# First attention stage: reordered score units at the start of each head group, and earlier row-maximum work and its loads for the next group

A Trainium2 kernel in raw Bass, reviewed for correctness before it was run.

## The reference

~~~python
import numpy as np
import jax
import jax.numpy as jnp
def _softmax(x, axis=-1):
    return jax.nn.softmax(x, axis=axis)
def _gelu(x):
    return jax.nn.gelu(x, approximate=True)
def _silu(x):
    return jax.nn.silu(x)
def _sigmoid(x):
    return jax.nn.sigmoid(x)
def _layernorm(x, axis=-1, eps=1e-05):
    m = jnp.mean(x, axis=axis, keepdims=True)
    v = jnp.var(x, axis=axis, keepdims=True)
    return (x - m) / jnp.sqrt(v + eps)
def _scatter_add(tgt, idx, src, axis=0):
    return tgt.at[idx].add(src)
def _segment_sum(src, seg, n):
    return jax.ops.segment_sum(src, seg, n)
kernel_name = 'mk_lm_tower_d2_tok_ids1024_r4_a06ec1'
def setup_inputs(seed: int=0):
    np.random.seed(seed)
    _w = jnp.asarray
    def _rec_inputs():
        import jax
        import jax.numpy as jnp
        _rk = jax.random.key(seed)
        x = jax.random.randint(jax.random.fold_in(_rk, 1), (8, 1024), 0, 8000, jnp.int32)
        return x
    x = _rec_inputs()
    def _L0_tok_setup():
        import jax, jax.numpy as jnp
        import numpy as np
        VOCAB = 8000
        EMB = 256
        key = jax.random.key(seed)
        k1, k2 = jax.random.split(key)
        tokens = jax.random.randint(k1, (8, 1024), 0, VOCAB, dtype=jnp.int64 if jax.config.jax_enable_x64 else jnp.int32)
        W = jax.random.normal(k2, (EMB, VOCAB), dtype=jnp.float32) * (1.0 / np.sqrt(VOCAB))
        return {'tokens': tokens, 'W': W}
    _L0_tok_all = _L0_tok_setup()
    _L0_tok_in = {k: v for k, v in _L0_tok_all.items() if k in ('W',)}
    del _L0_tok_all
    def _L0_attn_setup():
        import jax, jax.numpy as jnp
        import numpy as np
        B, C, D, H = (2, 512, 256, 16)
        HE = D // H
        key = jax.random.key(seed)
        k1, k2, k3, k4, k5 = jax.random.split(key, 5)
        s = 0.02
        return {'x': jax.random.normal(k1, (B, C, D), dtype=jnp.float32), 'Wqkv': jax.random.normal(k2, (HE, 3 * HE), dtype=jnp.float32) * s, 'bqkv': jax.random.normal(k3, (3 * HE,), dtype=jnp.float32) * s, 'Wr': jax.random.normal(k4, (D, D), dtype=jnp.float32) * s, 'br': jax.random.normal(k5, (D,), dtype=jnp.float32) * s}
    _L0_attn_all = _L0_attn_setup()
    _L0_attn_in = {k: v for k, v in _L0_attn_all.items() if k in ('Wqkv', 'bqkv', 'Wr', 'br')}
    del _L0_attn_all
    def _L0_ffn_setup():
        import jax, jax.numpy as jnp
        import numpy as np
        LN_EPS = 1e-05
        def _layernorm(x, g, b):
            m = jnp.mean(x, axis=-1, keepdims=True)
            v = jnp.mean(jnp.square(x - m), axis=-1, keepdims=True)
            return (x - m) * jax.lax.rsqrt(v + LN_EPS) * g + b
        K_TOP = 2
        key = jax.random.key(seed)
        ks = jax.random.split(key, 4)
        B, N, D, E = (8, 512, 256, 4)
        s = 0.02
        return {'x': jax.random.normal(ks[0], (B, N, D), dtype=jnp.float32), 'gate_W': jax.random.normal(ks[1], (D, E), dtype=jnp.float32) * s, 'gate_b': jnp.zeros((E,), jnp.float32), 'W1': jax.random.normal(ks[2], (E, D, D), dtype=jnp.float32) * s, 'b1': jnp.zeros((E, D), jnp.float32), 'g1': jnp.ones((E, D), jnp.float32), 'be1': jnp.zeros((E, D), jnp.float32), 'W2': jax.random.normal(ks[3], (E, D, D), dtype=jnp.float32) * s, 'b2': jnp.zeros((E, D), jnp.float32), 'g2': jnp.ones((E, D), jnp.float32), 'be2': jnp.zeros((E, D), jnp.float32)}
    _L0_ffn_all = _L0_ffn_setup()
    _L0_ffn_in = {k: v for k, v in _L0_ffn_all.items() if k in ('gate_W', 'gate_b', 'W1', 'b1', 'g1', 'be1', 'W2', 'b2', 'g2', 'be2')}
    del _L0_ffn_all
    def _L1_attn_setup():
        import jax, jax.numpy as jnp
        import numpy as np
        N, M, B = (512, 512, 1)
        D, H, DQK, DV = (256, 16, 64, 64)
        OFFSET = 0
        PARAM_SCALE = 0.02
        def _sincos(n, m, offset, d_x_kv, dtype):
            r = jnp.arange(offset - (m - 1), offset + (n - 1) + 1, dtype=dtype)
            inv_freq = 1.0 / 10000.0 ** (jnp.arange(0.0, d_x_kv, 2.0, dtype=dtype) / d_x_kv)
            phases = r[:, None] * inv_freq[None, :]
            return jnp.concatenate([jnp.sin(phases), jnp.cos(phases)], axis=-1)
        key = jax.random.key(seed)
        ks = jax.random.split(key, 7)
        return {'x_q': jax.random.normal(ks[0], (N, B, D), jnp.float32), 'x_kv': jax.random.normal(ks[1], (M, B, D), jnp.float32), 'to_q': jax.random.normal(ks[2], (DQK, H, D), jnp.float32) * PARAM_SCALE, 'to_k': jax.random.normal(ks[3], (DQK, H, D), jnp.float32) * PARAM_SCALE, 'to_v': jax.random.normal(ks[4], (DV, H, D), jnp.float32) * PARAM_SCALE, 'to_out': jax.random.normal(ks[5], (D, DV, H), jnp.float32) * PARAM_SCALE, 'for_pos_enc': jax.random.normal(ks[6], (DQK, H, D), jnp.float32) * PARAM_SCALE}
    _L1_attn_all = _L1_attn_setup()
    _L1_attn_in = {k: v for k, v in _L1_attn_all.items() if k in ('x_kv', 'to_q', 'to_k', 'to_v', 'to_out', 'for_pos_enc')}
    del _L1_attn_all
    def _L1_ffn_setup():
        import jax, jax.numpy as jnp
        import numpy as np
        BLOCK = 16
        _GRID = jnp.array([0.0, 0.5, 1.0, 1.5, 2.0, 3.0, 4.0, 6.0], dtype=jnp.float32)
        _MID = jnp.array([0.25, 0.75, 1.25, 1.75, 2.5, 3.5, 5.0], dtype=jnp.float32)
        def fp4_quant_dequant(x):
            shape = x.shape
            xb = x.reshape(shape[:-1] + (shape[-1] // BLOCK, BLOCK))
            scale = jnp.max(jnp.abs(xb), axis=-1, keepdims=True) / 6.0
            scale = jnp.maximum(scale, jnp.float32(1e-12))
            xn = xb / scale
            idx = jnp.searchsorted(_MID, jnp.abs(xn))
            q = _GRID[idx] * jnp.sign(xn) * scale
            return q.reshape(shape)
        def fp4_linear(x, w):
            xq = fp4_quant_dequant(x)
            wq = fp4_quant_dequant(w)
            return jnp.einsum('bsk,nk->bsn', xq, wq)
        key = jax.random.key(seed)
        k1, k2, k3, k4 = jax.random.split(key, 4)
        H, I = (256, 704)
        x = jax.random.normal(k1, (4, 1024, H), dtype=jnp.float32)
        w_gate = jax.random.normal(k2, (I, H), dtype=jnp.float32) * 0.02
        w_up = jax.random.normal(k3, (I, H), dtype=jnp.float32) * 0.02
        w_down = jax.random.normal(k4, (H, I), dtype=jnp.float32) * 0.02
        return {'x': x, 'w_gate': w_gate, 'w_up': w_up, 'w_down': w_down}
    _L1_ffn_all = _L1_ffn_setup()
    _L1_ffn_in = {k: v for k, v in _L1_ffn_all.items() if k in ('w_gate', 'w_up', 'w_down')}
    del _L1_ffn_all
    return {'x': x, 'L0_tok_W': _L0_tok_in['W'], 'L0_attn_Wqkv': _L0_attn_in['Wqkv'], 'L0_attn_bqkv': _L0_attn_in['bqkv'], 'L0_attn_Wr': _L0_attn_in['Wr'], 'L0_attn_br': _L0_attn_in['br'], 'L0_ffn_gate_W': _L0_ffn_in['gate_W'], 'L0_ffn_gate_b': _L0_ffn_in['gate_b'], 'L0_ffn_W1': _L0_ffn_in['W1'], 'L0_ffn_b1': _L0_ffn_in['b1'], 'L0_ffn_g1': _L0_ffn_in['g1'], 'L0_ffn_be1': _L0_ffn_in['be1'], 'L0_ffn_W2': _L0_ffn_in['W2'], 'L0_ffn_b2': _L0_ffn_in['b2'], 'L0_ffn_g2': _L0_ffn_in['g2'], 'L0_ffn_be2': _L0_ffn_in['be2'], 'L1_attn_x_kv': _L1_attn_in['x_kv'], 'L1_attn_to_q': _L1_attn_in['to_q'], 'L1_attn_to_k': _L1_attn_in['to_k'], 'L1_attn_to_v': _L1_attn_in['to_v'], 'L1_attn_to_out': _L1_attn_in['to_out'], 'L1_attn_for_pos_enc': _L1_attn_in['for_pos_enc'], 'L1_ffn_w_gate': _L1_ffn_in['w_gate'], 'L1_ffn_w_up': _L1_ffn_in['w_up'], 'L1_ffn_w_down': _L1_ffn_in['w_down']}
def reference(x, L0_tok_W, L0_attn_Wqkv, L0_attn_bqkv, L0_attn_Wr, L0_attn_br, L0_ffn_gate_W, L0_ffn_gate_b, L0_ffn_W1, L0_ffn_b1, L0_ffn_g1, L0_ffn_be1, L0_ffn_W2, L0_ffn_b2, L0_ffn_g2, L0_ffn_be2, L1_attn_x_kv, L1_attn_to_q, L1_attn_to_k, L1_attn_to_v, L1_attn_to_out, L1_attn_for_pos_enc, L1_ffn_w_gate, L1_ffn_w_up, L1_ffn_w_down):
    import jax
    import jax.numpy as jnp
    def _L0_tok_ref(tokens, W):
        import jax, jax.numpy as jnp
        import numpy as np
        VOCAB = 8000
        EMB = 256
        return W.T[tokens]
    def _L0_attn_ref(x, Wqkv, bqkv, Wr, br):
        import jax, jax.numpy as jnp
        import numpy as np
        B, C, D, H = (2, 512, 256, 16)
        HE = D // H
        b, c, d = x.shape
        h, he = (H, HE)
        xh = x.reshape(b, c, h, he).transpose(0, 2, 1, 3)
        qkv = jnp.einsum('bhce,ef->bhcf', xh, Wqkv) + bqkv
        q, k, v = jnp.split(qkv, 3, axis=-1)
        att = jnp.einsum('bhqe,bhke->bhqk', q, k) / jnp.sqrt(jnp.float32(he))
        mask = jnp.tril(jnp.ones((c, c), dtype=att.dtype), k=-1)
        att = jax.nn.softmax(att * mask, axis=-1)
        out = jnp.einsum('bhqk,bhke->bhqe', att, v)
        out = out.transpose(0, 2, 1, 3).reshape(b, c, d)
        out = out @ Wr + br
        return out
    def _L0_ffn_ref(x, gate_W, gate_b, W1, b1, g1, be1, W2, b2, g2, be2):
        import jax, jax.numpy as jnp
        import numpy as np
        LN_EPS = 1e-05
        def _layernorm(x, g, b):
            m = jnp.mean(x, axis=-1, keepdims=True)
            v = jnp.mean(jnp.square(x - m), axis=-1, keepdims=True)
            return (x - m) * jax.lax.rsqrt(v + LN_EPS) * g + b
        K_TOP = 2
        B, N, D = x.shape
        BN = B * N
        xf = x.reshape(BN, D)
        gate_scores = xf @ gate_W + gate_b
        topk_scores, topk_idx = jax.lax.top_k(gate_scores, K_TOP)
        weights = jax.nn.softmax(topk_scores, axis=-1)
        def expert(w1, bb1, gg1, bbe1, w2, bb2, gg2, bbe2):
            h = jax.nn.relu(_layernorm(xf @ w1 + bb1, gg1, bbe1))
            return _layernorm(h @ w2 + bb2, gg2, bbe2)
        all_out = jax.vmap(expert)(W1, b1, g1, be1, W2, b2, g2, be2)
        exp_out = all_out[topk_idx, jnp.arange(BN)[:, None]]
        out = jnp.sum(weights[..., None] * exp_out, axis=1)
        return (out + xf).reshape(B, N, D)
    def _L1_attn_ref(x_q, x_kv, to_q, to_k, to_v, to_out, for_pos_enc):
        import jax, jax.numpy as jnp
        import numpy as np
        N, M, B = (512, 512, 1)
        D, H, DQK, DV = (256, 16, 64, 64)
        OFFSET = 0
        PARAM_SCALE = 0.02
        def _sincos(n, m, offset, d_x_kv, dtype):
            r = jnp.arange(offset - (m - 1), offset + (n - 1) + 1, dtype=dtype)
            inv_freq = 1.0 / 10000.0 ** (jnp.arange(0.0, d_x_kv, 2.0, dtype=dtype) / d_x_kv)
            phases = r[:, None] * inv_freq[None, :]
            return jnp.concatenate([jnp.sin(phases), jnp.cos(phases)], axis=-1)
        n, b, _ = x_q.shape
        m = x_kv.shape[0]
        q = jnp.einsum('dhb,nab->ndah', to_q, x_q)
        k = jnp.einsum('dhc,mac->mdah', to_k, x_kv)
        content = jnp.einsum('ndah,mdah->nmah', q, k)
        sincos = _sincos(n, m, OFFSET, x_kv.shape[-1], x_q.dtype)
        pe_rel = jnp.einsum('dhb,rb->rdh', for_pos_enc, sincos)
        pl_rel = jnp.einsum('ndah,rdh->nrah', q, pe_rel)
        idx = jnp.arange(n)[:, None] - jnp.arange(m)[None, :] + (m - 1)
        position = pl_rel[jnp.arange(n)[:, None], idx]
        logits = content + position
        mask = jnp.triu(jnp.ones((n, m), bool), 1 + OFFSET)
        logits = jnp.where(mask[:, :, None, None], -jnp.inf, logits)
        weights = jax.nn.softmax(logits, axis=1)
        v = jnp.einsum('chb,mab->mach', to_v, x_kv)
        ctx = jnp.einsum('nmah,mach->nach', weights, v)
        out = jnp.einsum('dch,nach->nad', to_out, ctx)
        return out
    def _L1_ffn_ref(x, w_gate, w_up, w_down):
        import jax, jax.numpy as jnp
        import numpy as np
        BLOCK = 16
        _GRID = jnp.array([0.0, 0.5, 1.0, 1.5, 2.0, 3.0, 4.0, 6.0], dtype=jnp.float32)
        _MID = jnp.array([0.25, 0.75, 1.25, 1.75, 2.5, 3.5, 5.0], dtype=jnp.float32)
        def fp4_quant_dequant(x):
            shape = x.shape
            xb = x.reshape(shape[:-1] + (shape[-1] // BLOCK, BLOCK))
            scale = jnp.max(jnp.abs(xb), axis=-1, keepdims=True) / 6.0
            scale = jnp.maximum(scale, jnp.float32(1e-12))
            xn = xb / scale
            idx = jnp.searchsorted(_MID, jnp.abs(xn))
            q = _GRID[idx] * jnp.sign(xn) * scale
            return q.reshape(shape)
        def fp4_linear(x, w):
            xq = fp4_quant_dequant(x)
            wq = fp4_quant_dequant(w)
            return jnp.einsum('bsk,nk->bsn', xq, wq)
        gate = fp4_linear(x, w_gate)
        y = fp4_linear(x, w_up)
        h = jax.nn.silu(gate) * y
        return fp4_linear(h, w_down)
    h = _L0_tok_ref(x, L0_tok_W)
    h = h + _L0_attn_ref(_layernorm(h, axis=-1), L0_attn_Wqkv, L0_attn_bqkv, L0_attn_Wr, L0_attn_br)
    h = h + _L0_ffn_ref(_layernorm(h, axis=-1), L0_ffn_gate_W, L0_ffn_gate_b, L0_ffn_W1, L0_ffn_b1, L0_ffn_g1, L0_ffn_be1, L0_ffn_W2, L0_ffn_b2, L0_ffn_g2, L0_ffn_be2)
    h = h + _L1_attn_ref(_layernorm(h, axis=-1), L1_attn_x_kv, L1_attn_to_q, L1_attn_to_k, L1_attn_to_v, L1_attn_to_out, L1_attn_for_pos_enc)
    h = h + _L1_ffn_ref(_layernorm(h, axis=-1), L1_ffn_w_gate, L1_ffn_w_up, L1_ffn_w_down)
    return h
_drawn_inputs = setup_inputs
def setup_inputs(seed=0):
    import zlib
    import numpy as np
    out = dict(_drawn_inputs(seed))
    spreads = {'L0_ffn_gate_b': (0.0, 0.1),
     'L0_ffn_b1': (0.0, 0.1),
     'L0_ffn_g1': (1.0, 0.2),
     'L0_ffn_be1': (0.0, 0.1),
     'L0_ffn_b2': (0.0, 0.1),
     'L0_ffn_g2': (1.0, 0.2),
     'L0_ffn_be2': (0.0, 0.1)}
    factors = {'L1_attn_for_pos_enc': 4.475, 'L1_ffn_w_gate': 2.766}
    for name, (base, spread) in spreads.items():
        noise = np.random.default_rng([zlib.crc32(name.encode()), seed]).standard_normal(out[name].shape)
        drawn = base * np.exp(spread * noise) if base else spread * noise
        out[name] = jnp.asarray(drawn.astype(out[name].dtype))
    for name, factor in factors.items():
        out[name] = (out[name] * factor).astype(out[name].dtype)
    return out
~~~

## The kernel before

This version passed the check below.

Parts that the change does not touch are left out, as marked.

~~~python
from contextlib import ExitStack
import numpy as np
import concourse.bass as bass
from concourse import mybir
F32 = mybir.dt.float32
BF16 = mybir.dt.bfloat16
I32 = mybir.dt.int32
U32 = mybir.dt.uint32
ALU = mybir.AluOpType
ACT = mybir.ActivationFunctionType
AX = mybir.AxisListType
P = 128
B, S, D = 8, 1024, 256
VOCAB = 8000
TOKENS = B * S
TILES = TOKENS // P
TPB = S // P
HEADS, HE = 16, 16
HALVES = 2 * B
HPG = 4
EPS = 1e-5
SOFT = 1.0 / float(np.sqrt(HE))
STACK = 96
ROWS = STACK + 2
PAIRS_MX = HPG // 2
HALF = P // 2
MAX_PLAN = [
    ([(7, 0, 4)], None, (slice(7, 8), slice(0, 4))),
    ([(7, 4, 4)], (3, 1), (slice(7, 8), slice(4, 8))),
    ([(6, 0, 4)], None, (slice(6, 7), slice(0, 4))),
    ([(5, 0, 4)], None, (slice(5, 6), slice(0, 4))),
    ([(4, 0, 4)], None, (slice(4, 5), slice(0, 4))),
    ([(3, 0, 4)], (3, 1), (slice(3, 4), slice(0, 4))),
    ([(5, 4, 2), (6, 4, 2)], (1, 1), (slice(5, 7), slice(4, 6))),
    ([(1, 0, 2), (2, 0, 2)], (1, 1), (slice(1, 3), slice(0, 2))),
    ([(0, 0, 1), (2, 2, 1), (4, 4, 1), (6, 6, 1)], (0, 4), (slice(0, 8, 2), slice(7, 8))),
]
MAX_BANKS = len(MAX_PLAN)
FUTURE = -2.0 ** 126
SCORE_BANKS, RING_BANKS = 2, 4
def score_units(kt, hh):
    if kt < TPB // 2:
        u = 2 * (HPG * kt + hh)
        return [(u, P * kt, 512), (u + 1, 512, S)]
    return [(TPB * HPG + HPG * (kt - TPB // 2) + hh, P * kt, S)]
STAGE = 2 * HPG * S
UNITS = TPB * HPG + TPB // 2 * HPG
assert UNITS % SCORE_BANKS == 0
def wait_apart(eng, *waits):
    values = [value if isinstance(value, int) else eng.to_reg(value) for _, value in waits]
    if not all(isinstance(value, int) for value in values):
        eng.wait_ge(waits[0][0], 1)
    for (sem, _), value in zip(waits, values):
        eng.wait_ge(sem, value)
AT = {
    0: {"LN_STATS": 1, "LN_NORM": 3, "XT": 6, "PV_COPY": 0, "TMP": 0, "PT": 5, "OT": 21, "WR": 22, "RSUM": 5, "SUF": 9, "QK": 8, "QK_STEP": 2, "MID_LAG": 2, "V": 12, "VG": 0, "LOAD": 11, "MX": 6, "MX_END": 29, "MX_CURVE": 1.2},
    1: {"PV_COPY": 0, "TMP": 0, "PT": 2, "WR": 1, "V": 8, "VG": 6, "LOAD": 6, "MX": 3, "MX_END": 28, "MX_CURVE": 1.2},
    "V_IN": 0, "WR_IN": 1,
}
ALONE = {"LN_STATS": 0, "LN_NORM": 1, "XT": 2, "QK": 8, "QK_STEP": 1, "MID_LAG": 1, "V": 12, "PV_COPY": 1, "TMP": 2, "PT": 5, "OT": 11,
         "WR": 14, "VG": 14, "LOAD": 14, "MX": 15, "MX_END": 31, "MX_CURVE": 1.0}
def window(gi, ot, wr, tail, prologue, v, scores, following, load_max=False):
    others = {}
    pos_of = AT[gi] if scores else ALONE
    def at(pos, *events):
        others.setdefault(min(pos, 31), []).extend(events)
    if prologue:
        at(pos_of["LN_STATS"], ("LN_STATS",))
        at(pos_of["LN_NORM"], ("LN_NORM",))
        at(pos_of["XT"], ("R", "XT", "act", 0), ("R", "XT", "act", 1))
    if tail:
        at(pos_of["PV_COPY"], ("PV", -1, 7), ("PV_COPY", -1))
        at(pos_of["TMP"], ("TMP", -1))
        at(pos_of["PT"], ("R", "PT", "dve", -1, 0), ("R", "PT", "dve", -1, 1), ("OM", -1))
    if ot:
        at(pos_of["OT"], ("R", "OT", "act", 0), ("R", "OT", "act", 1))
    if wr:
        for j in range(4):
            at(pos_of["WR"] + (j // 2 if scores else 0), ("R", "WR", "dve", j))
    if gi == 0 and scores:
        at(pos_of["RSUM"], ("RSUM",))
        at(pos_of["SUF"], ("R", "SUF", "dve", 0), ("R", "SUF", "dve", 1))
    if prologue:
        for n in range(4):
            at(pos_of["QK"] + n * pos_of["QK_STEP"], ("R", "QK", "act", n // 2, n % 2))
            at(pos_of["QK"] + n * pos_of["QK_STEP"] + pos_of["MID_LAG"], ("MID", n // 2, n % 2))
    if v:
        at(pos_of["V"], ("R", "V", "dve", 0), ("R", "V", "dve", 1))
    if following:
        at(pos_of["VG"], ("VG",))
        at(pos_of["LOAD"], ("LOAD",))
        if not scores:
            at(pos_of["LOAD"], *(("LOAD_FIRST", p) for p in range(PAIRS_MX)))
        uses = []
        for p in range(PAIRS_MX):
            for k in range(MAX_BANKS):
                uses.append([("R", "MX", "dve", 2 * p, k), ("R", "MX", "dve", 2 * p + 1, k)])
                if p and k == 3:
                    uses[-1] += [("R", "CT", "dve", p - 1)]
                if p and k == 4 and load_max:
                    uses[-1] += [("LOAD_MAX", p - 1)]
            uses[-1] += [("MAX_FINAL", p)]
        uses.append([("R", "CT", "dve", PAIRS_MX - 1), ("EQ",)] + ([("LOAD_MAX", PAIRS_MX - 1)] if load_max else []))
        lo, hi = pos_of["MX"], pos_of["MX_END"]
        for n, u in enumerate(uses):
            at(int(lo + (hi - lo) * (n / len(uses)) ** pos_of["MX_CURVE"]), *u)
    events = []
    for pos in range(32 if scores else max(others, default=-1) + 1):
        if scores:
            kt, h = divmod(pos, HPG)
            events.append(("S", kt, h))
            if h == HPG - 1 and kt >= 1:
                events.append(("PV", 0, kt - 1))
        events += others.pop(pos, [])
    return [(gi,) + e for e in events]
def number(events, start):
    out, (u, dve, act) = [], start
    for e in events:
        if e[1] == "R":
            dve, act = dve + (e[3] == "dve"), act + (e[3] == "act")
            out.append(e + ((u, dve if e[3] == "dve" else act),))
            u += 1
        else:
            out.append(e)
    return out, (u, dve, act)
def plan():
    v1, wr1 = bool(AT["V_IN"]), bool(AT["WR_IN"])
    sections = {
        "init": window(1, False, False, False, True, True, False, True, True),
        "first": window(0, False, False, False, True, not v1, True, True, True) + window(1, False, False, True, False, v1, True, True, True),
        "loop": window(0, True, not wr1, True, True, not v1, True, True, True) + window(1, False, wr1, True, False, v1, True, True, True),
        "last": window(0, True, not wr1, True, False, False, True, True) + window(1, False, wr1, True, False, False, True, False),
        "final": window(0, True, True, True, False, False, False, False),
    }
    out, at = {}, (0, 0, 0)
    for name in ("init", "first", "loop", "last", "final"):
        out[name], end = number(sections[name], at)
        per = tuple(b - a for a, b in zip(at, end))
# ... lines 139 to 142 left out
def attention_one(nc, dram, h, shared):
    plans = plan()
    with ExitStack() as ctx:
        def sb(name, shape, dt=F32):
            return ctx.enter_context(nc.sbuf_tensor(name, shape, dt))
        def sem(name):
            return ctx.enter_context(nc.semaphore(name))
# ... lines 150 to 187 left out
        O = sb("O", [P, TPB, P])
        OT = sb("OT", [P, S])
        scoresT = [ctx.enter_context(nc.psum_tensor(f"scoresT{i}", [P, 512], F32)) for i in range(SCORE_BANKS)]
        ring = [ctx.enter_context(nc.psum_tensor(f"ring{i}", [P, 512], F32)) for i in range(RING_BANKS)]
        pv = ctx.enter_context(nc.psum_tensor("pv", [P, S], F32))
# ... lines 193 to 206 left out
        WEIGHTS = 8 * 2 + 2 + 8
# ... lines 208 to 214 left out
        def use(section, *name):
            return [e for e in plans[section] if e[1] == "R" and (e[2],) + e[4:-1] == name][0]
        def read(eng, section, num, e):
            dve = e[3] == "dve"
            eng.wait_ge(read_dve if dve else read_act, num(e[-1][1], 1 if dve else 2))
        def read_before(eng, section, num, how=lambda eng, w: wait(eng, *w)):
            first = [e for e in plans[section] if e[1] == "R" and e[3] == "dve"][0]
            how(eng, (read_dve, num(first[-1][1] - 1, 1)))
        def bank_free(pe, section, num, e):
            uses = [x for x in plans[section] if x[1] == "R"]
            k = uses.index(e)
            if k >= RING_BANKS:
                read(pe, section, num, uses[k - RING_BANKS])
            elif e[-1][0] >= RING_BANKS:
                first = [x for x in uses if x[3] == "dve"][0]
                wait(pe, read_dve, num(first[-1][1] - RING_BANKS + k, 1))
        def sections(eng, run):
            run("init", -1, 0)
# ... lines 233 to 237 left out
        with nc.Block() as block:
            @block.sync
            def _(sp):
# ... lines 241 to 255 left out
                def run(section, hb, it):
                    num = numbers(section, it)
                    for e in plans[section]:
                        g, par = 2 * hb + e[0] + 1, (e[0] + 1) % 2
                        if e[1] == "LOAD":
                            if section == "loop":
                                wait_apart(sp, (parts_ok, 4 * (hb + 1 + e[0])), (st_ok, UNITS * (g - 1) + 2 * HPG))
                            else:
                                sp.wait_ge(parts_ok, 4 * (hb + 1 + e[0]))
                                wait(sp, st_ok, UNITS * (g - 1) + 2 * HPG)
                            for hh in range(HPG):
                                rows = slice(16 * (HPG * par + hh), 16 * (HPG * par + hh) + 16)
                                def put(stack, lo, n, src):
                                    sp.dma_start(stack[lo:lo + 16 * n, par, hh, :], src).then_inc(stack_in[hh // 2], 16)
                                put(Qs, 0, 3, parts[rows, 0, 0:3, :])
                                put(Ks, 0, 3, parts[rows, 1, 0:1, :].broadcast_to([16, 3, S]))
                                put(Qs, 48, 2, parts[rows, 0, 0:2, :])
                                put(Ks, 48, 2, parts[rows, 1, 1:2, :].broadcast_to([16, 2, S]))
                                put(Qs, 80, 1, parts[rows, 0, 0:1, :])
                                put(Ks, 80, 1, parts[rows, 1, 2:3, :])
                        elif e[1] in ("LOAD_FIRST", "LOAD_MAX"):
                            p, first = e[2], e[1] == "LOAD_FIRST"
                            if first:
                                wait_apart(sp, (parts_ok, 4 * (hb + 2)))
                            else:
                                wait_apart(sp, (parts_ok, 4 * (hb + 2)), (m_ok, PAIRS_MX * g + p + 1))
                            lo = 16 * (HPG * (par if first else 1 - par) + 2 * p)
                            rows = slice(lo, lo + 32)
                            for i in range(2):
                                sp.dma_start(Qm[i:P:2, p, :], parts[rows, 0, i:i + 1, :].broadcast_to([32, 2, S])).then_inc(max_in[p], 16)
                                sp.dma_start(Km[i:P:2, p, :], parts[rows, 1, 0:2, :]).then_inc(max_in[p], 16)
                        elif e[1] == "R" and e[2] == "CT":
                            read(sp, section, num, e)
                            for i in range(2):
                                sp.dma_start(Qs[STACK:ROWS, par, 2 * e[4] + i, :],
                                             ct[16 * i:16 * i + 16, par, e[4], :]).then_inc(shift_in[e[4]], 16)
                sections(sp, run)
                sp.wait_ge(st_ok, UNITS * 2 * HALVES)
                for dst, src in shared["ahead"]:
                    sp.dma_start(dst, src).then_inc(shared["ahead_in"], 16)
            @block.gpsimd
            def _(pool):
# ... lines 298 to 327 left out
                def run(section, hb, it):
                    num = numbers(section, it)
                    for e in plans[section]:
                        gi, kind = e[0], e[1]
                        G = 2 * hb + gi
                        if kind == "S":
                            kt, hh = e[2:]
                            n = 4 * kt + hh
                            wait_apart(pool, (exp_ok, UNITS * G + score_units(kt, hh)[0][0] + 1))
                            d = probs[:, n % 8, P * kt:P * kt + P]
                            nc.gpsimd.affine_select(out=d, in_=d, compare_op=ALU.is_gt, fill=0.0, base=0,
                                                    pattern=[[1, P]], channel_multiplier=-1).then_inc(mask_ok, 1)
                            if section == "first" and gi * 32 + n < TILES - TPB:
                                gather(TPB + gi * 32 + n, gat1)
# ... lines 342 to 351 left out
                        elif kind == "MID":
                            w, c = e[2:4]
                            pool.wait_ge(mid_ok, 4 * (hb + 1) + 2 * w + c + 1)
                            nc.gpsimd.tensor_tensor(parts[:, w, 2, 512 * c:512 * c + 512], f32part[:, c, :],
                                                    parts[:, w, 1, 512 * c:512 * c + 512], ALU.subtract).then_inc(parts_ok, 1)
                        elif kind == "RSUM":
                            read_before(pool, section, num, wait_apart)
                            for t in range(TPB - 2, -1, -1):
                                if t == TPB - 2:
# ... lines 361 to 368 left out
                        elif kind == "MAX_FINAL":
                            g, par, n = G + 1, (gi + 1) % 2, PAIRS_MX * (G + 1) + e[2]
                            two = slice(2 * e[2], 2 * e[2] + 2)
                            wait_apart(pool, (m_ok, n + 1))
                            c1, c2, m = c12[:, par, two, 0, :], c12[:, par, two, 1, :], m32[:, par, two, :]
                            nc.gpsimd.tensor_copy(c1, m).then_inc(cm_c, 1)
                            pool.wait_ge(cm_c, 2 * n + 1)
                            nc.gpsimd.tensor_tensor(c2, m, c1, ALU.subtract).then_inc(cm_c, 1)
                            pool.wait_ge(cm_c, 2 * n + 2)
                            nc.gpsimd.tensor_tensor(cf[:, par, two, :], c1, c2, ALU.add).then_inc(cm_ok, 1)
                        elif kind == "TMP":
                            g, par = G - 1, (gi + 1) % 2
# ... lines 381 to 390 left out
                        elif kind == "OM":
# ... lines 392 to 394 left out
                            for j in range(2):
                                pool.wait_ge(rd_ok, 2 * g + j + 1)
                                t = slice(4 * j, 4 * j + 4)
                                nc.gpsimd.tensor_tensor(
                                    O[:, t, 64 * par:64 * par + 64].rearrange("p t (h e) -> p t h e", h=HPG),
                                    acc[:, t, :, 0:HE],
                                    rden[:, t, :, None].broadcast_to([P, 4, HPG, HE]), ALU.mult).then_inc(o_ok, 1)
                sections(pool, run)
            @block.scalar
            def _(act):
                def run(section, hb, it):
                    num = numbers(section, it)
                    for e in plans[section]:
                        gi, kind = e[0], e[1]
                        G = 2 * hb + gi
                        if kind == "S":
                            kt, hh = e[2:]
                            n = 4 * kt + hh
                            wait(act, pv_ok, 8 * G + kt - 1)
                            for u, lo, hi in score_units(kt, hh):
                                act.wait_ge(st_ok, UNITS * G + u + 1)
                                nc.scalar.activation(probs[:, n % 8, lo:hi], scoresT[u % SCORE_BANKS][:, lo % 512:(hi - 1) % 512 + 1],
                                                     ACT.Exp, scale=SOFT).then_inc(exp_ok, 1)
                        elif kind == "R" and e[3] == "act":
                            act.wait_ge(filled, num(e[-1][0], 0) + 1)
                            src = ring[e[-1][0] % RING_BANKS]
                            if e[2] == "XT":
                                c = e[4]
                                nc.scalar.activation(xT[:, 512 * c:512 * c + 512], src[:], ACT.Copy).then_inc(read_act, 1)
                            elif e[2] == "QK":
                                w, c = e[4:6]
                                if w == 0 and c == 0:
# ... lines 427 to 429 left out
                                    for s in max_in:
                                        wait(act, s, 16 * 4 * 2 * (hb + 1))
                                wait(act, parts_ok, 4 * (hb + 1) + 2 * w + c - 1)
                                nc.scalar.activation(f32part[:, c, :], src[:], ACT.Identity, bias=b_q[:, w:w + 1])
                                nc.scalar.activation(parts[:, w, 0, 512 * c:512 * c + 512], src[:], ACT.Identity,
                                                     bias=b_q[:, w:w + 1]).then_inc(read_act, 1)
                            elif e[2] == "OT":
                                c = e[4]
                                nc.scalar.activation(OT[:, 512 * c:512 * c + 512], src[:], ACT.Copy).then_inc(read_act, 1)
                        elif kind == "MID":
                            w, c = e[2:4]
# ... lines 441 to 443 left out
                        elif kind == "EQ":
                            g, par = G + 1, (gi + 1) % 2
                            act.wait_ge(cm_ok, PAIRS_MX * (g + 1))
                            nc.scalar.activation(eq[:, par], cf[:, par], ACT.Exp, scale=-SOFT).then_inc(eq_ok, 1)
                        elif kind == "PV_COPY":
# ... lines 449 to 456 left out
            def _(dve):
                nc.vector.memset(Ks[STACK:P, :, :, :], -1.0).then_inc(minus_ok, 1)
                dve.wait_ge(const_ok, 3)
                def run(section, hb, it):
                    num = numbers(section, it)
                    for e in plans[section]:
                        gi, kind = e[0], e[1]
                        G = 2 * hb + gi
# ... lines 465 to 483 left out
                        elif kind == "VG":
# ... lines 485 to 489 left out
                            nc.vector.tensor_copy(Vg[:, nxt, :, :, 0:HE],
                                                  Vh[:, :, 64 * nxt:64 * nxt + 64].rearrange("p t (h e) -> p t h e", h=HPG)).then_inc(vg_ok, 1)
                        elif kind == "MAX_FINAL":
                            read(dve, section, num, [x for x in plans[section] if x[0] == gi and x[1] == "R" and x[2] == "MX"
                                                     and x[4:6] == (2 * e[2] + 1, MAX_BANKS - 1)][0])
                            nc.vector.tensor_reduce(m32[:, nxt, 2 * e[2]:2 * e[2] + 2, :], cand[:], AX.X, ALU.max).then_inc(m_ok, 1)
                        elif kind == "R" and e[3] == "dve":
                            src = ring[e[-1][0] % RING_BANKS]
                            dve.wait_ge(filled, num(e[-1][0], 0) + 1)
                            if e[2] == "MX":
                                hh, k = e[4:6]
                                if k == 0:
                                    wait(dve, m_ok, PAIRS_MX * g + hh // 2)
                                tiles, cols = MAX_PLAN[k][2]
                                c = cand[:, hh % 2, tiles, cols]
# ... lines 505 to 520 left out
                            elif e[2] == "PT":
# ... lines 522 to 528 left out
                                nc.vector.reciprocal(rden[:, t, :], acc[:, t, :, HE]).then_inc(rd_ok, 1)
                            elif e[2] == "WR":
                                j = e[4]
                                x = h[:, bass.ds(TPB * ((hb - 1) // 2) + 2 * j, 2), :]
# ... lines 533 to 535 left out
            def _(pe):
# ... lines 537 to 539 left out
                def run(section, hb, it):
                    num = numbers(section, it)
                    for e in plans[section]:
                        gi, kind = e[0], e[1]
                        G = 2 * hb + gi
                        g, nxt = G + 1, (gi + 1) % 2
                        if kind == "S":
                            kt, hh = e[2:]
                            if kt == 0 and hh % 2 == 0:
                                pe.wait_ge(stack_in[hh // 2], 16 * 12 * (G + 1))
                                pe.wait_ge(shift_in[hh // 2], 16 * 2 * (G + 1))
                            for u, lo, hi in score_units(kt, hh):
                                wait(pe, exp_ok, UNITS * G + u + 1 - SCORE_BANKS)
                                nc.tensor.matmul(scoresT[u % SCORE_BANKS][:, lo % 512:(hi - 1) % 512 + 1],
                                                 Ks[0:ROWS, gi, hh, P * kt:P * kt + P],
                                                 Qs[0:ROWS, gi, hh, lo:hi], start=True, stop=True).then_inc(st_ok, 1)
                        elif kind == "PV":
                            rel, kt = e[2:]
                            v = G + rel
                            par = (gi + rel) % 2
                            if kt == 0:
                                wait(pe, pvS_ok, 2 * v)
                                pe.wait_ge(vg_ok, v + 1)
                            pe.wait_ge(mask_ok, 32 * v + 4 * kt + 4)
                            pe.wait_ge(exp_ok, UNITS * v + score_units(kt, HPG - 1)[-1][0] + 1)
                            for lo, hi in ((P * kt, 512), (512, S)) if kt < 4 else ((P * kt, S),):
                                for hh in range(HPG):
                                    ins = nc.tensor.matmul(pv[32 * hh:32 * hh + 32, lo:hi], Vg[:, par, kt, hh, :],
                                                           probs[:, (4 * kt + hh) % 8, lo:hi], start=(kt == 0),
                                                           stop=(kt == (3 if hi == 512 else 7)), tile_position=(0, 32 * hh))
                            ins.then_inc(pv_ok, 1)
                        elif kind == "R" and e[2] == "MX":
                            hh, k = e[4:6]
                            if hh % 2:
                                continue
                            pair = e, [x for x in plans[section] if x[:4] == e[:4] and x[4:6] == (hh + 1, k)][0]
                            if k == 0:
                                pe.wait_ge(max_in[hh // 2], 16 * 4 * (g + 1))
                            for x in pair:
                                bank_free(pe, section, num, x)
                            out = [ring[x[-1][0] % RING_BANKS] for x in pair]
                            half = [slice(HALF * i, HALF * i + HALF) for i in range(2)]
                            runs, diagonal, _ = MAX_PLAN[k]
                            every = diagonal == (0, 4)
                            def mask(at, n, start, stop):
                                for i in range(2):
                                    for j in range(2):
                                        ins = nc.tensor.matmul(out[j][:, P * at:P * (at + n)], ident2[half[j], i, :],
                                                               future2[half[j], i:i + 1, :].broadcast_to([HALF, n, P]),
                                                               start=start and i == 0, stop=stop and i == 1,
                                                               tile_position=(half[j].start, 0))
                                        if stop and i == 1 and at + n == 4:
                                            ins.then_inc(filled, 1)
                            if every:
                                mask(0, 4, True, False)
                            at = 0
                            for i, j, n in runs:
                                masked = not every and diagonal == (at + n - 1, 1)
                                stop = at + n == 4 if every else not masked
                                for x in range(2):
                                    ins = nc.tensor.matmul(out[x][:, P * at:P * (at + n)], Qm[half[x], hh // 2, P * i:P * i + P],
                                                           Km[half[x], hh // 2, P * j:P * (j + n)], start=not every, stop=stop,
                                                           tile_position=(half[x].start, 0))
                                    if at + n == 4 and stop:
                                        ins.then_inc(filled, 1)
                                at += n
                                if masked:
                                    mask(at - 1, 1, False, True)
                        elif kind == "R":
                            bank_free(pe, section, num, e)
                            out = ring[e[-1][0] % RING_BANKS]
                            if e[2] == "XT":
                                for t in range(4 * e[4], 4 * e[4] + 4):
                                    pe.wait_ge(xn_ok, TPB * (hb + 1) + t + 1)
                                    ins = nc.tensor.transpose(out[:, P * (t % 4):P * (t % 4) + P], xn[:, t, :], ident[:])
                            elif e[2] == "QK":
                                w, c = e[4:6]
                                read(pe, section, num, use(section, "XT", c))
                                ins = nc.tensor.matmul(out[:], w_qkv[:, w, :], xT[:, 512 * c:512 * c + 512], start=True, stop=True)
                            elif e[2] == "V":
                                for t in range(4 * e[4], 4 * e[4] + 4):
                                    ins = nc.tensor.matmul(out[:, P * (t % 4):P * (t % 4) + P], xT[:, P * t:P * t + P],
                                                           w_qkv[:, 2, :], start=True, stop=True)
                            elif e[2] == "SUF":
                                read_before(pe, section, num)
                                pe.wait_ge(rsum_ok, hb + 1)
                                for t in range(4 * e[4], 4 * e[4] + 4):
                                    o = out[:, P * (t % 4):P * (t % 4) + P]
                                    ins = nc.tensor.matmul(o, upper[:], Vh[:, t, :], start=True, stop=(t == TPB - 1))
                                    if t < TPB - 1:
                                        ins = nc.tensor.matmul(o, ones[:], Rsum[:, t, :], start=False, stop=True)
                            elif e[2] == "CT":
                                pe.wait_ge(cm_ok, PAIRS_MX * g + e[4] + 1)
                                ins = nc.tensor.transpose(out[0:32, 0:64].bitcast(BF16),
                                                          c12[:, nxt, 2 * e[4]:2 * e[4] + 2].rearrange("p h c t -> p (h c t)"), ident_b[:])
                            elif e[2] == "PT":
                                pe.wait_ge(pvS_ok, 2 * (G - 1) + e[5] + 1)
                                for t in range(4 * e[5], 4 * e[5] + 4):
                                    ins = nc.tensor.transpose(out[:, P * (t % 4):P * (t % 4) + P], pvS[:, P * t:P * t + P], ident[:])
                            elif e[2] == "OT":
                                pe.wait_ge(o_ok, 4 * (hb - 1) + 3 + e[4])
                                for t in range(4 * e[4], 4 * e[4] + 4):
                                    ins = nc.tensor.transpose(out[:, P * (t % 4):P * (t % 4) + P], O[:, t, :], ident[:])
                            elif e[2] == "WR":
                                read(pe, section, num, use(section, "OT", e[4] // 2))
                                for t in range(2 * e[4], 2 * e[4] + 2):
                                    ins = nc.tensor.matmul(out[:, D * (t % 2):D * (t % 2) + D], OT[:, P * t:P * t + P],
                                                           w_r[:, bass.ds((hb - 1) % 2, 1), :] if section == "loop"
                                                           else w_r[:, (hb - 1) % 2, :], start=True, stop=True)
                            ins.then_inc(filled, 1)
                sections(pe, run)
E4 = 4
KEYS = 8
PAIRS = HEADS // 2
MASKED = -3.0e38
BLOCK = 16
INNER = 704
CHUNKS = -(-INNER // P)
LAST = INNER - (CHUNKS - 1) * P
SIXTH = float(np.float32(1.0 / 6.0))
TINY = 1e-12
BELOW = 1.0 - 2.0 ** -24
EXPONENT = 0x7F800000
HALF_STEP = 1.5 * 2.0 ** 22
STEEP, LIFT = float(np.sqrt(2.0 ** 22 / 6.0)), 2.0 ** 24 / 3.0
# ... lines 665 to 668 left out
def prepare(nc, dram, w, wf, staged, staged_in):
    with ExitStack() as ctx:
        def sb(name, shape, dt=F32):
            return ctx.enter_context(nc.sbuf_tensor(name, shape, dt))
        def sem(name):
            return ctx.enter_context(nc.semaphore(name))
# ... lines 675 to 682 left out
        WIDTH = {"w_gate": CHUNKS * D, "w_up": CHUNKS * D, "w_down": 2 * INNER}
# ... lines 684 to 688 left out
        ps = [ctx.enter_context(nc.psum_tensor(f"prep{i}", [P, 512], F32)) for i in range(4)]
        turn = [ctx.enter_context(nc.psum_tensor(f"turn{i}", [P, 512], F32)) for i in range(4)]
# ... lines 691 to 705 left out
        KV = [(xkv[:], dram["xkv"][0:KEYS, :]), (waves[:], dram["waves"])]
        QO = [(too[:], dram["too"])]
        LOADS = [
# ... lines 709 to 718 left out
        with nc.Block() as block:
# ... lines 720 to 775 left out
            def _(dve):
                for n in ("w_gate", "w_up"):
                    nc.vector.memset(vals[n][LAST:P, (CHUNKS - 1) * D:CHUNKS * D], 0.0).then_inc(padded, 1)
                def scales(k):
# ... lines 780 to 794 left out
                    link(nc.vector.tensor_scalar(e.bitcast(U32), v.bitcast(U32), EXPONENT, None, ALU.bitwise_and), 6)
                    nc.vector.tensor_scalar(e, e, 1.0, HALF_STEP, ALU.max, ALU.mult).then_inc(scaled, 1)
                dve.wait_ge(rows_in, 32)
                nc.vector.tensor_copy(pieces[:, 0], rows[:]).then_inc(split, 1)
# ... lines 799 to 847 left out
            def _(pe):
# ... lines 849 to 872 left out
                for b, (n, c, parts) in enumerate(banks):
                    if n == "w_down":
                        pe.wait_ge(down_grid, 3)
                    else:
                        pe.wait_ge(on_grid, 3 * names.index(n) + 3)
                    if b >= 4:
                        pe.wait_ge(kept, b - 3)
# ... lines 880 to 886 left out
def experts_and_attention_two(nc, dram, h, w):
    BEFORE, BEHIND = 4, 7
    FIRST_LOOP, LAST_LOOP, UNROLL = 12, TILES - BEFORE, 4
# ... lines 890 to 894 left out
    with ExitStack() as ctx:
        def sb(name, shape, dt=F32):
            return ctx.enter_context(nc.sbuf_tensor(name, shape, dt))
        def two(name, shape, dt=F32):
            return [sb(f"{name}_{a}", shape, dt) for a in range(2)]
        def sem(name):
            return ctx.enter_context(nc.semaphore(name))
# ... lines 902 to 919 left out
        mm1 = [ctx.enter_context(nc.psum_tensor(f"mm1_{i}", [P, 512], F32)) for i in range(2)]
        mmT = [ctx.enter_context(nc.psum_tensor(f"mmT_{i}", [P, 512], F32)) for i in range(2)]
        mm2 = [ctx.enter_context(nc.psum_tensor(f"mm2_{i}", [P, 512], F32)) for i in range(2)]
        in_ps = ctx.enter_context(nc.psum_tensor("in_ps", [P, 512], F32))
        sum_ps = ctx.enter_context(nc.psum_tensor("sum_ps", [P, 512], F32))
# ... lines 925 to 949 left out
        with nc.Block() as block:
# ... lines 951 to 1133 left out
            def _(dve):
# ... lines 1135 to 1137 left out
                def run(i, par):
# ... lines 1139 to 1175 left out
                    if on(i, 5):
                        dve.wait_ge(lg_ok, i - 5 + 1)
                        nc.vector.tensor_reduce(lm[:], lg[:], AX.X, ALU.max).then_inc(lm_ok, 1)
                    if on(i, 0):
                        stats_a(0)
# ... lines 1181 to 1184 left out
                        nc.vector.tensor_tensor(ge[:], them, mine, ALU.is_equal).then_inc(gate_c, 1)
                        nc.vector.tensor_reduce(gm[:], gs[:], AX.X, ALU.max).then_inc(gate_c, 1)
                    if on(i, -2):
                        t = i + 2
# ... lines 1189 to 1264 left out
def ffn(nc, dram, h, w):
    FIRST_LOOP, LAST_LOOP, UNROLL = 8, TILES - 8, 4
    HALF = INNER // 2
    WIDE = INNER + D
    NB = WIDE // BLOCK
    BEHIND = 4
# ... lines 1271 to 1274 left out
    with ExitStack() as ctx:
        def sb(name, shape, dt=F32):
            return ctx.enter_context(nc.sbuf_tensor(name, shape, dt))
        def sem(name):
            return ctx.enter_context(nc.semaphore(name))
# ... lines 1280 to 1292 left out
        gate = [ctx.enter_context(nc.psum_tensor(f"gate{a}", [P, 512], F32)) for a in range(2)]
        up = [ctx.enter_context(nc.psum_tensor(f"up{a}", [P, 512], F32)) for a in range(2)]
        four_ps = ctx.enter_context(nc.psum_tensor("four_ps", [P, 512], F32))
        rest_ps = ctx.enter_context(nc.psum_tensor("rest_ps", [P, 512], F32))
        down = ctx.enter_context(nc.psum_tensor("down_ps", [P, 512], F32))
        small = ctx.enter_context(nc.psum_tensor("small_ps", [P, 512], F32))
# ... lines 1299 to 1302 left out
        LARGEST, SCALE, INVERSE, VAL = 1, 2, 3, 4
# ... lines 1304 to 1317 left out
        with nc.Block() as block:
# ... lines 1319 to 1435 left out
            def _(dve):
# ... lines 1437 to 1442 left out
                def run(i, a4, g):
# ... lines 1444 to 1464 left out
                    if due:
                        if on(i, -3):
                            dve.wait_ge(x_ok, r + 1)
                        if on(i, 1):
                            dve.wait_ge(hid_ok, 2 * (i - 1) + 2)
                        nc.vector.tensor_reduce(largest[:, at], blocks(src), AX.X, ALU.max, apply_absolute_value=True).then_inc(step_ok, 1)
                    if on(i, -7):
                        nc.vector.bn_stats(st[:, (a4 + 3) % 4, :], h[:, i + 7, :]).then_inc(st_ok, 1)
                    if due:
                        dve.wait_ge(step_ok, 4 * r + LARGEST)
                        wait(dve, grid_ok, r - 1)
                        nc.vector.tensor_scalar(scale[q][:, at], largest[:, at], SIXTH, TINY, ALU.mult, ALU.max).then_inc(step_ok, 1)
                        dve.wait_ge(step_ok, 4 * r + SCALE)
                        nc.vector.reciprocal(inverse[:, at], scale[q][:, at]).then_inc(step_ok, 1)
# ... lines 1479 to 1490 left out
def build(nc, dram):
    with ExitStack() as ctx:
        def sb(name, shape, dt=F32):
            return ctx.enter_context(nc.sbuf_tensor(name, shape, dt))
# ... lines 1495 to 1499 left out
        staged_in = ctx.enter_context(nc.semaphore("staged_in"))
        ahead = list(zip(staged, (dram[n] for n in ("tok_", "top", "tov", "toq"))))
        made = ctx.enter_context(nc.semaphore("ident_made"))
# ... lines 1503 to 1515 left out
        with ExitStack() as inner:
            def wsb(name, shape, dt=F32):
                return inner.enter_context(nc.sbuf_tensor("w_" + name, shape, dt))
# ... lines 1519 to 1534 left out
def kernel(**inputs):
# ... lines 1536 to 1556 left out
    dram = {name: nc.dram_tensor(f"in_{name}", x.shape, mybir.dt.from_np(x.dtype), kind="ExternalInput").ap()
            for name, x in arrays.items()}
    dram["out"] = nc.dram_tensor("out", (TOKENS, D), F32, kind="ExternalOutput").ap()
# ... lines 1560 to 1563 left out
~~~

## The change

The change starts each head group with two key tiles of heads 0 and 1 before it touches heads 2 and 3, so the second pair's stacked operands and shift rows may arrive later without stalling the tensor engine. Unit numbers and mask counts now come from an `ORDER` table. The row-maximum matmuls start earlier. `LOAD_MAX` is released as soon as the last matmul that reads its buffers has finished, and `CT` waits only for the two bf16 parts it transposes. The last `CT` and `EQ` move to the end of the window.

~~~diff
--- before.py
+++ after.py
@@ -37,13 +37,17 @@
 ]
 MAX_BANKS = len(MAX_PLAN)
 FUTURE = -2.0 ** 126
 SCORE_BANKS, RING_BANKS = 2, 4
+ORDER = [(kt, hh) for kt in range(TPB) for hh in range(HPG)]
+ORDER[2:6] = [(1, 0), (1, 1), (0, 2), (0, 3)]
 def score_units(kt, hh):
+    n = ORDER.index((kt, hh))
     if kt < TPB // 2:
-        u = 2 * (HPG * kt + hh)
-        return [(u, P * kt, 512), (u + 1, 512, S)]
-    return [(TPB * HPG + HPG * (kt - TPB // 2) + hh, P * kt, S)]
+        return [(2 * n, P * kt, 512), (2 * n + 1, 512, S)]
+    return [(TPB // 2 * HPG + n, P * kt, S)]
+def masks_before(kt):
+    return 1 + max(ORDER.index((kt, hh)) for hh in range(HPG))
 STAGE = 2 * HPG * S
 UNITS = TPB * HPG + TPB // 2 * HPG
 assert UNITS % SCORE_BANKS == 0
 def wait_apart(eng, *waits):
@@ -52,10 +56,10 @@
         eng.wait_ge(waits[0][0], 1)
     for (sem, _), value in zip(waits, values):
         eng.wait_ge(sem, value)
 AT = {
-    0: {"LN_STATS": 1, "LN_NORM": 3, "XT": 6, "PV_COPY": 0, "TMP": 0, "PT": 5, "OT": 21, "WR": 22, "RSUM": 5, "SUF": 9, "QK": 8, "QK_STEP": 2, "MID_LAG": 2, "V": 12, "VG": 0, "LOAD": 11, "MX": 6, "MX_END": 29, "MX_CURVE": 1.2},
-    1: {"PV_COPY": 0, "TMP": 0, "PT": 2, "WR": 1, "V": 8, "VG": 6, "LOAD": 6, "MX": 3, "MX_END": 28, "MX_CURVE": 1.2},
+    0: {"LN_STATS": 1, "LN_NORM": 3, "XT": 6, "PV_COPY": 0, "TMP": 0, "PT": 5, "OT": 21, "WR": 22, "RSUM": 5, "SUF": 9, "QK": 8, "QK_STEP": 2, "MID_LAG": 2, "V": 12, "VG": 0, "LOAD": 11, "MX": 4, "MX_END": 28, "MX_CURVE": 1.1},
+    1: {"PV_COPY": 0, "TMP": 0, "PT": 2, "WR": 1, "V": 8, "VG": 6, "LOAD": 6, "MX": 2, "MX_END": 28, "MX_CURVE": 1.1},
     "V_IN": 0, "WR_IN": 1,
 }
 ALONE = {"LN_STATS": 0, "LN_NORM": 1, "XT": 2, "QK": 8, "QK_STEP": 1, "MID_LAG": 1, "V": 12, "PV_COPY": 1, "TMP": 2, "PT": 5, "OT": 11,
          "WR": 14, "VG": 14, "LOAD": 14, "MX": 15, "MX_END": 31, "MX_CURVE": 1.0}
@@ -94,21 +98,19 @@
         uses = []
         for p in range(PAIRS_MX):
             for k in range(MAX_BANKS):
                 uses.append([("R", "MX", "dve", 2 * p, k), ("R", "MX", "dve", 2 * p + 1, k)])
-                if p and k == 3:
+                if p and k == 4:
                     uses[-1] += [("R", "CT", "dve", p - 1)]
-                if p and k == 4 and load_max:
-                    uses[-1] += [("LOAD_MAX", p - 1)]
-            uses[-1] += [("MAX_FINAL", p)]
-        uses.append([("R", "CT", "dve", PAIRS_MX - 1), ("EQ",)] + ([("LOAD_MAX", PAIRS_MX - 1)] if load_max else []))
+            uses[-1] += [("MAX_FINAL", p)] + ([("LOAD_MAX", p)] if load_max else [])
         lo, hi = pos_of["MX"], pos_of["MX_END"]
         for n, u in enumerate(uses):
             at(int(lo + (hi - lo) * (n / len(uses)) ** pos_of["MX_CURVE"]), *u)
+        at(31, ("R", "CT", "dve", PAIRS_MX - 1), ("EQ",))
     events = []
     for pos in range(32 if scores else max(others, default=-1) + 1):
         if scores:
-            kt, h = divmod(pos, HPG)
+            kt, h = ORDER[pos]
             events.append(("S", kt, h))
             if h == HPG - 1 and kt >= 1:
                 events.append(("PV", 0, kt - 1))
         events += others.pop(pos, [])
@@ -277,9 +279,11 @@
                             p, first = e[2], e[1] == "LOAD_FIRST"
                             if first:
                                 wait_apart(sp, (parts_ok, 4 * (hb + 2)))
                             else:
-                                wait_apart(sp, (parts_ok, 4 * (hb + 2)), (m_ok, PAIRS_MX * g + p + 1))
+                                last = [x for x in plans[section] if x[0] == e[0] and x[1:3] == ("R", "MX")
+                                        and x[4:6] == (2 * p + 1, MAX_BANKS - 1)][0]
+                                wait_apart(sp, (parts_ok, 4 * (hb + 2)), (filled, num(last[-1][0], 0) + 1))
                             lo = 16 * (HPG * (par if first else 1 - par) + 2 * p)
                             rows = slice(lo, lo + 32)
                             for i in range(2):
                                 sp.dma_start(Qm[i:P:2, p, :], parts[rows, 0, i:i + 1, :].broadcast_to([32, 2, S])).then_inc(max_in[p], 16)
@@ -559,9 +563,9 @@
                             par = (gi + rel) % 2
                             if kt == 0:
                                 wait(pe, pvS_ok, 2 * v)
                                 pe.wait_ge(vg_ok, v + 1)
-                            pe.wait_ge(mask_ok, 32 * v + 4 * kt + 4)
+                            pe.wait_ge(mask_ok, 32 * v + masks_before(kt))
                             pe.wait_ge(exp_ok, UNITS * v + score_units(kt, HPG - 1)[-1][0] + 1)
                             for lo, hi in ((P * kt, 512), (512, S)) if kt < 4 else ((P * kt, S),):
                                 for hh in range(HPG):
                                     ins = nc.tensor.matmul(pv[32 * hh:32 * hh + 32, lo:hi], Vg[:, par, kt, hh, :],
@@ -628,9 +632,9 @@
                                     ins = nc.tensor.matmul(o, upper[:], Vh[:, t, :], start=True, stop=(t == TPB - 1))
                                     if t < TPB - 1:
                                         ins = nc.tensor.matmul(o, ones[:], Rsum[:, t, :], start=False, stop=True)
                             elif e[2] == "CT":
-                                pe.wait_ge(cm_ok, PAIRS_MX * g + e[4] + 1)
+                                pe.wait_ge(cm_c, 2 * (PAIRS_MX * g + e[4]) + 2)
                                 ins = nc.tensor.transpose(out[0:32, 0:64].bitcast(BF16),
                                                           c12[:, nxt, 2 * e[4]:2 * e[4] + 2].rearrange("p h c t -> p (h c t)"), ident_b[:])
                             elif e[2] == "PT":
                                 pe.wait_ge(pvS_ok, 2 * (G - 1) + e[5] + 1)
~~~

## The check

The check is the build for the chip, then a run in the instruction-level simulator with its race detector on. The run must end, and the outputs must be finite and agree with the reference within bounds. The ways it can end:

A. it passes
B. a data race: two accesses to the same memory (SBUF, PSUM or DRAM) that nothing orders, a PSUM bank conflict among them
C. a semaphore race: a wait that different increments can meet, or an increment or clear that is not ordered with a wait and can change what the wait sees
D. deadlock or hang: instructions wait on each other for ever, whether the build finds the cycle, the simulator stops, or the run times out
E. NaN or inf turns up in an output or on the way
F. wrong values: finite, but they differ from the reference by more than the check allows
G. a read of memory that was never written or still holds another tile's data, or an access out of bounds
H. the build refuses the kernel: no space, an operand or instruction that the hardware rules do not allow, or a check of the builder such as low-precision accumulation
I. the chip stops the program with an error

## The review, before the run

**Unit numbering.** `ORDER` is now (0,0),(0,1),(1,0),(1,1),(0,2),(0,3),(1,2),(1,3),(2,0)… It is still a permutation. Units 0–31 cover positions 0–15, and `TPB // 2 * HPG + n` starts at 32, so there are 48 units. PE and ACT walk `u` in order, so `scoresT[u % SCORE_BANKS]` with `exp_ok` at `u + 1 - SCORE_BANKS` stays sound.

**probs slots.** Slots stay `(4*kt+hh) % 8`. The first eight positions use slots 0,1,4,5,2,3,6,7, all distinct. (1,0) at position 2 waits `pv_ok` 8G, which covers `PV(-1,7)` issued at position 0. Safe.

**PV.** `masks_before(0)` is 6, `masks_before(1)` is 8, and later values are 4kt+4. The exp wait for kt=0 is unit 11 plus 1, the last kt=0 unit. Safe.

**Gathers in "first".** The first eight still cover the same eight tiles, only reordered. The wait on `gat1` is not shown. A wait on the total would be unaffected.

**LOAD_MAX.** `filled` rises only on PE, in ring order. The chosen use is (2p+1, 8), the last reader of `Qm`/`Km` pair p. It also lies after PE's `max_in[p]` wait, so the new increments follow that wait. `parts_ok` 4(hb+2) places them after ACT's `max_in` wait in QK. Safe.

**LOAD_MAX blocking SP.** LOAD_MAX 0 in group 0 sits near position 13, and SP blocks there until the last MID near 16. Nothing before 16 needs a later SP event, so there is no cycle.

**CT.** `cm_c` at 2n+2 follows both writes of `c12` for that pair. `EQ` keeps `cm_ok`. The last four ring uses of a section with following work are still DVE reads, as `bank_free` assumes. Safe.

**shift_in.** The CT transposes sit late on PE, after both `shift_in` waits of the window. The next DMAs are therefore ordered after them. Safe.

**stack_in: least trust.** PE waits `stack_in[hh // 2]` for `16 * 12 * (G + 1)` only at `kt == 0 and hh % 2 == 0`. SP writes the next group's stack after `st_ok` reaches `UNITS * (g - 1) + 2 * HPG`, that is UNITS·G + 8.

In the old order, units 0–7 were (0,0)…(0,3). Eight finished matmuls therefore proved that PE had passed both `stack_in` waits of group G. Buffer reuse alone would need only UNITS·G, because PE runs in order, so the extra 8 appears to be there for exactly this.

In the new order, units 0–7 are (0,0),(0,1),(1,0),(1,1), which use heads 0 and 1 only. (0,2), with its wait on `stack_in[1]`, is unit 8. `st_ok` = UNITS·G + 8 therefore says nothing about `stack_in[1]`.

With numbers, in section "first" with G=0:
- PE at unit 8 waits `stack_in[1] >= 192`, the 12 DMAs issued in "init".
- SP needs `parts_ok >= 4`, already met, and `st_ok >= 8`, met after unit 7.
- SP may then issue group 1's 24 DMAs, 12 of them on `stack_in[1]`.

No visible wait on `stack_in[1]` shows that group 0's 12 DMAs on it have completed by then. SP's intervening CT wait goes through `read_dve`, not through `stack_in[1]`.

The Trainium skill's DMA page says completion is not FIFO per issuing engine, and that two DMAs sharing a semaphore can fill each other's count. So such a wait can be met with the next group's increments while head 2 or 3 of the waited group is still landing.

The loop repeats this for every even G. For odd G, `parts_ok` 4(hb+2) may order the loads through ACT's QK waits, part of which is not shown. The LOAD wait was not moved with the order; 9 or more units would have been needed.

In simulated time the old loads probably finish long before, so values would likely be right. A detector that follows ordering should still report the semaphore.

**Numerics and shapes.** No arithmetic changes. Every score is computed with the same operands.

Chances: A 0.13, B 0.04, C 0.76, D 0.04, E 0.005, F 0.015, G 0.005, H 0.005, I 0.00.

Forecast: C.

## The result

The version failed with a semaphore race.

~~~text
SemaphoreRace: SP (I-279) increments semaphore 124:stack_in1 from 576 to 592 and is not ordered after PE (I-4806)'s wait for it >= 576, which can be met by SP (I-219) (incremented it to 400), SP (I-220) (incremented it to 416), SP (I-221) (incremented it to 432), SP (I-222) (incremented it to 448), SP (I-223) (incremented it to 464), SP (I-224) (incremented it to 480), SP (I-225) (incremented it to 496), SP (I-226) (incremented it to 512), SP (I-227) (incremented it to 528), SP (I-228) (incremented it to 544), SP (I-229) (incremented it to 560), SP (I-230) (incremented it to 576) and also by SP (I-220) (incremented it to 416), SP (I-221) (incremented it to 432), SP (I-222) (incremented it to 448), SP (I-223) (incremented it to 464), SP (I-224) (incremented it to 480), SP (I-225) (incremented it to 496), SP (I-226) (incremented it to 512), SP (I-227) (incremented it to 528), SP (I-228) (incremented it to 544), SP (I-229) (incremented it to 560), SP (I-230) (incremented it to 576) and this update: on hardware the wait may pass after either.
~~~

## The repair

A later version passed the same check. Against the failing version:

~~~diff
--- before.py
+++ after.py
@@ -255,22 +255,22 @@
                         rows, half = slice(HALF * j, HALF * j + HALF), slice(HALF * i, HALF * i + HALF)
                         sp.dma_start(ident2[rows, i, :], ident_b[half, :]).then_inc(w_in, 16)
                         sp.dma_start(future2[rows, i, :], future[half, :]).then_inc(w_in, 16)
                 def run(section, hb, it):
                     num = numbers(section, it)
                     for e in plans[section]:
                         g, par = 2 * hb + e[0] + 1, (e[0] + 1) % 2
                         if e[1] == "LOAD":
                             if section == "loop":
-                                wait_apart(sp, (parts_ok, 4 * (hb + 1 + e[0])), (st_ok, UNITS * (g - 1) + 2 * HPG))
+                                wait_apart(sp, (parts_ok, 4 * (hb + 1 + e[0])), (st_ok, UNITS * (g - 1) + 4 * HPG))
                             else:
                                 sp.wait_ge(parts_ok, 4 * (hb + 1 + e[0]))
-                                wait(sp, st_ok, UNITS * (g - 1) + 2 * HPG)
+                                wait(sp, st_ok, UNITS * (g - 1) + 4 * HPG)
                             for hh in range(HPG):
                                 rows = slice(16 * (HPG * par + hh), 16 * (HPG * par + hh) + 16)
                                 def put(stack, lo, n, src):
                                     sp.dma_start(stack[lo:lo + 16 * n, par, hh, :], src).then_inc(stack_in[hh // 2], 16)
                                 put(Qs, 0, 3, parts[rows, 0, 0:3, :])
                                 put(Ks, 0, 3, parts[rows, 1, 0:1, :].broadcast_to([16, 3, S]))
                                 put(Qs, 48, 2, parts[rows, 0, 0:2, :])
                                 put(Ks, 48, 2, parts[rows, 1, 1:2, :].broadcast_to([16, 2, S]))
                                 put(Qs, 80, 1, parts[rows, 0, 0:1, :])
~~~

## Why

**The fault.** The new order moves PE's second stack wait later, while SP's wait that relied on its old place keeps its number.

PE waits for a pair's stacks only at the first key tile of that pair: `if kt == 0 and hh % 2 == 0:` followed by `pe.wait_ge(stack_in[hh // 2], 16 * 12 * (G + 1))`. SP releases the next group's stack loads on `UNITS * (g - 1) + 2 * HPG`, which is 48·G + 8 with G = g − 1.

Before the change, units 0 to 7 were key tile 0 of heads 0 to 3, two units each. Head 2 began at unit 4. Eight completed matmuls therefore proved that PE had passed both stack waits of group G, because PE runs its stream in order.

With `ORDER[2:6] = [(1, 0), (1, 1), (0, 2), (0, 3)]`, units 0 to 7 belong to heads 0 and 1 only. The matmuls of (0,2) are units 8 and 9, and the wait on `stack_in[1]` stands just before unit 8. A count of 8 no longer says anything about that wait.

**The message in numbers.**
- Heads 2 and 3 contribute six DMAs each, so one group adds 12 × 16 = 192 to `stack_in[1]`.
- The wait for 576 = 192 × 3 belongs to G = 2, that is hb = 1 and gi = 0.
- I-219 to I-230 are that group's own 12 loads, which raise the count from 384 to 576.
- I-279 raises it from 576 to 592, so it is the first `stack_in[1]` load of group 3.
- SP may issue I-279 once `st_ok` reaches 2·48 + 8 = 104, which is before unit 8 of group 2.

Nothing orders I-279 after PE's wait. As the message lists, I-220 to I-230 plus I-279 also make twelve increments, with I-219 still outstanding.

**The repair.** Both forms of the LOAD wait, the one for "loop" and the one for the other sections, go from `2 * HPG` to `4 * HPG`, that is to 48·G + 16. Sixteen completed units cover positions 0 to 7 of `ORDER`, the first two key tiles of all four heads. Unit 8 is among them, so PE has passed the `stack_in[1]` wait before SP issues any load of the next group.

This cures the race, because the later increments no longer exist when the wait is met. By the arithmetic 9 would be the smallest sufficient number (not run). The wait for 16 adds no cycle that the printed code shows: LOAD sits at position 11 of the even window and 6 of the odd one, and the first sixteen units of either need no SP event that follows it; the repaired version also ran to its end.

The repair changes nothing else. The new `LOAD_MAX` wait on `filled`, the `CT` wait on `cm_c`, `masks_before`, the unit formula and the shifted `AT` positions all remain in the version that passed, so none of them is enough by itself to cause this report.

**Not settled.** The same arithmetic applies to every even G, yet the report names G = 2 and not G = 0. The printed text does not explain why the first group drew no report. For odd G, the loads wait on `parts_ok` at 4·(hb + 2), which may order them through ACT waits in lines left out.

## On a chip

It could do harm on a chip, though the window looks narrow: a load of group 3 could complete the count while a load of group 2 for head 2 or 3 is still landing, and PE would multiply stale rows of `Qs` or `Ks`. The Trainium skill's DMA page reports stale reads on trn2 from two in-flight DMAs sharing one semaphore, and says completion is not FIFO per issuing engine. No chip run of this kernel is shown, and the group 2 loads are issued well before group 3's, in the preceding window.

## The review in hindsight

The review forecast C and named the cause. The deciding step was to ask what the constant 8 in SP's `st_ok` wait proved, and then to list which heads units 0 to 7 cover under each order: "(0,2), with its wait on `stack_in[1]`, is unit 8." Its remark that "9 or more units would have been needed" fits the repair, which uses 16.

One detail differs from the run. The review worked the numbers "in section "first" with G=0", with a wait for 192, and the report named the wait for 576, which is G = 2. The review had said that "The loop repeats this for every even G", so the reported case is covered, but the lack of a report at G = 0 is left unexplained by the printed code.

## What to carry to other kernels

When a change reorders numbered work, list every wait on that count, in every engine, and write down what each constant proved under the old order. A count can prove two things at once: that a buffer is free, and that the consumer has passed its wait on a shared DMA semaphore. The second proof can be lost without any change to the waiting line. If loads of successive groups share a semaphore, check that the next group's loads are released by an event that follows a wait, such as the consumer's, which saw all of the previous group's loads complete.
